# A change to a kernel

A Trainium2 kernel in raw Bass. Each change is traced through the code before it is run; then its result is given, and at the end why.

## The inputs

From the reference program:

~~~python
kernel_name = 'mk_gnn_preln_d4_gnn_r8_104db3'
~~~

The reference program's inputs, by name, type and shape:

~~~text
x: float32 [6250, 128]
src: int32 [106250]
dst: int32 [106250]
edge_weight: float32 [106250]
L0_gnn_Wq: float32 [128, 128]
L0_gnn_bq: float32 [128]
L0_gnn_Wk: float32 [128, 128]
L0_gnn_bk: float32 [128]
L0_gnn_Wv: float32 [128, 128]
L0_gnn_bv: float32 [128]
L0_gnn_Ws: float32 [128, 128]
L0_gnn_bs: float32 [128]
L0_gnn_Wg: float32 [384, 1]
L0_gnn_bg: float32 [1]
L0_gnn_gamma: float32 [128]
L0_gnn_beta: float32 [128]
L0_gnn_alpha: float32 []
L1_gnn_mlp_w1: float32 [256, 64]
L1_gnn_mlp_b1: float32 [64]
L1_gnn_mlp_w2: float32 [64, 1]
L1_gnn_mlp_b2: float32 [1]
L1_gnn_conv_w: float32 [128, 128]
L1_gnn_conv_b: float32 [128]
L2_gnn_W1: float32 [128, 128]
L2_gnn_b1: float32 [128]
L2_gnn_W2: float32 [128, 128]
L2_gnn_b2: float32 [128]
L3_gnn_W: float32 [4, 128, 32]
L3_gnn_a_l: float32 [4, 32, 1]
L3_gnn_a_r: float32 [4, 32, 1]
L3_gnn_bias: float32 [128]
~~~

## The kernel

This version passes the check below. Parts that the changes do not touch are left out, as marked.

~~~python
import concourse.bass as bass
from concourse import mybir
from contextlib import ExitStack
fp32 = mybir.dt.float32
bf16 = mybir.dt.bfloat16
i32 = mybir.dt.int32
ALU = mybir.AluOpType
ACT = mybir.ActivationFunctionType
AX = mybir.AxisListType.X
P = 128
N = 6250
E = 106250
F = 128
H = 4
D = F // H
# ... lines 16 to 19 left out
T = -(-E // (P * 32)) * 32
# ... lines 21 to 24 left out
GB = 7
GROUPS = NB // GB
DVE_TILES = 2
CH = 32
# ... lines 29 to 31 left out
SCALE = 1.0 / float(D) ** 0.5
assert NB % GB == 0 and T % CH == 0 and BATCHES % 2 == 0
class Chain:
    def __init__(self, eng, sem, start=0):
        self.eng, self.sem, self.start, self.n = eng, sem, start, 0
# ... lines 37 to 49 left out
def gnn_kernel(nc, a, out):
    ctx = ExitStack()
    def sb(name, shape, dt=fp32, where=None):
        return (where or ctx).enter_context(nc.sbuf_tensor(name, shape, dt))
    def ps(where, name, shape):
        return where.enter_context(nc.psum_tensor(name, shape, fp32))
    def sem(where, name):
        s = nc.alloc_semaphore(name)
        where.sems.append(s)
        return s
# ... lines 60 to 64 left out
    tab_b = dram("tab_b", [ROWS, F // 2])
    tab_row = dram("tab_row", [ROWS, F])
    tab_wh = dram("tab_wh", [ROWS, F + H])
    tab_er = dram("tab_er", [ROWS, H])
    spill = dram("spill", [P, T, F])
    src_lo = dram("src_lo", [1, EP])
    with ctx:
# ... lines 72 to 99 stand in the diff
            lo_i = sb("lo_i", [P, T], i32, cx)
            lo_f = sb("lo_f", [P, T], fp32, cx)
            s_in = sem(cx, "s_in")
            s_lo = sem(cx, "s_lo")
            s_lostored = sem(cx, "s_lostored")
            s_zero = sem(cx, "s_zero")
            s_pad = sem(cx, "s_pad")
# ... lines 107 to 113 left out
            pW = ps(cx, "pW", [P, 2, F])
            loads = [(w_of["in"][:, k * F:(k + 1) * F], a["L0_gnn_W" + c]) for k, c in enumerate("qvks")]
# ... lines 116 to 131 left out
            with nc.Block() as block:
                @block.sync
                def _(sp):
# ... lines 135 to 144 left out
                    for to, of in loads:
                        sp.dma_start(to, of).then_inc(s_ld, 16)
                    for k, name in enumerate(("L3_gnn_a_l", "L3_gnn_a_r")):
                        for h in range(H):
                            sp.dma_start(att[h * D:(h + 1) * D, k * H + h:k * H + h + 1], a[name][h]).then_inc(s_att, 16)
# ... lines 150 to 153 left out
                    sp.dma_start(src_lo.rearrange("o (p t) -> (o p) t", t=T), lo_f[:]).then_inc(s_lostored, 16)
                    sp.wait_ge(s_lostored, 16)
                    sp.wait_ge(s_ld, 16 * len(loads))
                    sp.wait_ge(s_att, 16 * 2 * H)
# ... lines 158 to 160 left out
                def _(pool):
# ... lines 162 to 165 left out
                    nc.gpsimd.memset(ident[:], 0.0).then_inc(s_io, 1)
                    pool.wait_ge(s_io, 2)
                    nc.gpsimd.affine_select(out=ident[:], in_=ident[:], compare_op=ALU.not_equal, fill=1.0,
                                            base=0, pattern=[[-1, P]], channel_multiplier=1).then_inc(s_io, 1)
                @block.vector
                def _(dve):
# ... lines 172 to 177 left out
                    nc.vector.memset(one[:], 1.0).then_inc(s_set, 1)
# ... lines 179 to 190 left out
                    nc.vector.tensor_copy(gatT[:], pW[:, 0, :]).then_inc(s_gatc, 1)
                    dve.wait_ge(s_wa, 1)
                    nc.vector.tensor_copy(w_of["gat"][:, F:F + 2 * H], pW[:, 1, 0:2 * H])
                @block.tensor
                def _(pe):
                    pe.wait_ge(s_ld, 16 * len(loads))
                    pe.wait_ge(s_io, 3)
                    nc.tensor.transpose(pW[:, 0, :], w_of["gat"][:, 0:F], ident[:]).then_inc(s_gatT, 1)
                    pe.wait_ge(s_gatc, 1)
                    pe.wait_ge(s_att, 16 * 2 * H)
                    nc.tensor.matmul(pW[:, 1, 0:2 * H], gatT[:], att[:], start=True, stop=True).then_inc(s_wa, 1)
        def onehot(dst, n, pI, tiles=TB):
# ... lines 203 to 205 left out
        def edge_pass():
            table, win = tab_ax, tab_b
            RW, WW = table.shape[1], win.shape[1]
            v0 = F // 2
            with Phase(nc) as cx:
                L = "l1_"
                rows = sb(L + "rows", [P, 2 * TB, RW], fp32, cx)
                hot = sb(L + "hot", [P, 2, TB, P], fp32, cx)
                hotT = sb(L + "hotT", [P, 2, TB, P], fp32, cx)
                winr = sb(L + "winr", [P, 2 * TB, WW], fp32, cx)
                pT = ps(cx, L + "pT", [P, TB, P])
                pI = ps(cx, L + "pI", [P, 4 * P])
                s_iota = sem(cx, L + "s_iota")
                pK = ps(cx, L + "pK", [P, 2, TB, max(WW, F // 2)])[:, :, :, 0:WW]
# ... lines 220 to 222 left out
                s_used = sem(cx, L + "s_used")
                s_hot = sem(cx, L + "s_hot")
                s_tr = sem(cx, L + "s_tr")
                s_hotT = sem(cx, L + "s_hotT")
# ... lines 227 to 250 left out
                with nc.Block() as block:
                    @block.sync
                    def _(sp):
# ... lines 254 to 258 left out
                        def load_windows(n):
                            b = n % 2
                            _, at = nc.values_load_multi_w_load_instructions(
# ... lines 262 to 264 left out
                            for u in range(TB):
                                sp.dma_start(winr[:, b * TB + u, :], win[bass.ds(at[u], P), :]).then_inc(s_win[b], 16)
# ... lines 267 to 279 left out
                    def _(pool):
                        pool.sem_inc(s_used, 2)
                        for n in range(BATCHES):
                            b = n % 2
                            pool.wait_ge(s_used, n + 1)
                            pool.wait_ge(s_spill[b], 16 * (n // 2 + 1))
                            for u in range(TB):
                                t = n * TB + u
                                nc.gpsimd.indirect_dma_start(
                                    rows[:, b * TB + u, :], None, table,
                                    bass.IndirectOffsetOnAxis(src_idx[:, t:t + 1], 0)).then_inc(s_rows[b], 16)
                    @block.tensor
                    def _(pe):
                        def turn(n, b):
                            pe.wait_ge(s_hot, n + 1)
                            for u in range(TB):
                                last = nc.tensor.transpose(pT[:, u, :], hot[:, b, u, :], ident[:])
                            last.then_inc(s_tr, 1)
                        def spread(n, b, i):
                            pe.wait_ge(s_win[b], i * (16 * TB) + 16 * TB)
                            pe.wait_ge(s_used, n + 1)
                            for u in range(TB):
                                last = nc.tensor.matmul(pK[:, b, u, :], hotT[:, b, u, :], winr[:, b * TB + u, :],
                                                        start=True, stop=True)
                            last.then_inc(s_dst, 1)
# ... lines 305 to 309 left out
                        def step(n, b, i):
                            pe.wait_ge(s_hotT, n + 1)
# ... lines 312 to 327 left out
                    def _(act_e):
                        def copy_turned(n, b):
                            act_e.wait_ge(s_tr, n + 2)
                            act_e.wait_ge(s_dst, n + 1)
                            nc.scalar.activation(hotT[:, b, 0:4, :], pT[:, 0:4, :], ACT.Copy)
                            nc.scalar.activation(hotT[:, b, 4:8, :], pT[:, 4:8, :], ACT.Copy).then_inc(s_hotT, 1)
                        copy_turned(0, 0)
                        with act_e.Fori(0, ROUNDS) as i:
                            for b in range(2):
                                n = i * 2 + b
                                act_e.wait_ge(s_pre, n + 3)
                                nc.scalar.activation(act[:, b], pre[:, b], ACT.Gelu).then_inc(s_act, 1)
                                copy_turned(n + 1, 1 - b)
                                act_e.wait_ge(s_logit, n + 1)
                                nc.scalar.activation(score[:, bass.ds(n * TB, TB)], logit[:, b], ACT.Sigmoid,
                                                     bias=col[:, 0:1]).then_inc(s_edge, 1)
                        act_e.wait_ge(s_dend, 2)
                        nc.scalar.activation(dinv[:], dinv[:], ACT.Sqrt).then_inc(s_sqrt, 1)
                    @block.vector
                    def _(dve):
                        nc.vector.tensor_copy(pI[:, 0:P], iota[:]).then_inc(s_iota, 1)
                        dve.wait_ge(s_iota, 1)
# ... lines 350 to 356 left out
                        dve.sem_inc(s_tr, 1)
                        onehot(hot[:, 0], 0, pI).then_inc(s_hot, 1)
                        def meet(n, b, i):
                            rb = rows[:, b * TB:(b + 1) * TB, :]
                            dve.wait_ge(s_tr, n + 1)
                            onehot(hot[:, 1 - b], n + 1, pI).then_inc(s_hot, 1)
                            dve.wait_ge(s_dst, n + 3)
                            dve.wait_ge(s_rows[b], i * (16 * TB) + 16 * TB)
                            nc.vector.tensor_tensor(pre[:, b], rb[:, :, 0:WW], pK[:, b], ALU.add).then_inc(s_pre, 1)
                        def mlp_out(n, b):
# ... lines 367 to 371 left out
                            nc.vector.tensor_reduce(logit[:, b], act[:, b], AX, ALU.add).then_inc(s_logit, 1)
                        def degree_operands(n, b):
# ... lines 374 to 377 left out
                            nc.vector.tensor_tensor(
                                hi[:, b, :, NB:2 * NB], pI[:, 0:NB].unsqueeze(1).to_broadcast([P, TB, NB]),
                                dhi[:, bass.ds(n * TB, TB)].unsqueeze(2).to_broadcast([P, TB, NB]),
                                ALU.is_equal).then_inc(s_count, 1)
                            dve.wait_ge(s_edge, n + 1)
                            dve.wait_ge(s_count, n + 1)
                            nc.vector.tensor_tensor(
                                hi[:, b, :, 0:NB], hi[:, b, :, NB:2 * NB],
                                score[:, bass.ds(n * TB, TB)].unsqueeze(2).to_broadcast([P, TB, NB]),
                                ALU.mult).then_inc(s_hi, 1)
# ... lines 388 to 396 left out
                        meet(BATCHES - 1, 1, ROUNDS - 1)
# ... lines 398 to 401 left out
                        nc.vector.tensor_scalar(dinv[:], pD[:], 1.0, None, ALU.add).then_inc(s_dend, 1)
                        dve.wait_ge(s_sqrt, 1)
                        nc.vector.reciprocal(dinv[:], dinv[:])
        def attend(layer):
            table, win = {0: (tab_qv, tab_k), 3: (tab_wh, tab_er)}[layer]
            RW, WW = table.shape[1], win.shape[1]
            v0 = {0: F, 3: 0}[layer]
            scale, eps = (SCALE, 0.0) if layer == 0 else (1.0, 1e-8)
# ... lines 410 to 423 stand in the diff
                wrow = sb(L + "wrow", [P, 2, G, F], fp32, cx)
                logit = sb(L + "logit", [P, 2, P], fp32, cx)
                dch = sb(L + "dch", [P, 2, P + 2], i32, cx)
                same = sb(L + "same", [P, P + 1], fp32, cx)
                brk = sb(L + "brk", [P, P + 1], fp32, cx)
                mk = sb(L + "mk", [P, 2 * CH], fp32, cx)
                link01 = sb(L + "link01", [P, 2, CH + 1], fp32, cx)
                linkbig = sb(L + "linkbig", [P, 2, CH + 1], fp32, cx)
                fw = sb(L + "fw", [P, P], fp32, cx)
                bwp = sb(L + "bwp", [P, CH - 1 + P], fp32, cx)
                ex = sb(L + "ex", [P, P + 1], fp32, cx)
                datM = sb(L + "datM", [P, CH + 1], fp32, cx)
                datD = sb(L + "datD", [P, CH + 1], fp32, cx)
                datB = sb(L + "datB", [P, CH + 1], fp32, cx)
                runF = sb(L + "runF", [P, CH + 1], fp32, cx)
                runB = sb(L + "runB", [P, CH + 1], fp32, cx)
                start = sb(L + "start", [P, CH], fp32, cx)
# ... lines 441 to 456 stand in the diff
                s_dst = sem(cx, L + "s_dst")
                s_part = sem(cx, L + "s_part")
                s_used = sem(cx, L + "s_used")
                s_marks = sem(cx, L + "s_marks")
                s_lg = sem(cx, L + "s_lg")
                s_diff = sem(cx, L + "s_diff")
                s_exp = sem(cx, L + "s_exp")
                s_soft = sem(cx, L + "s_soft")
                s_w = sem(cx, L + "s_w")
                s_wt = sem(cx, L + "s_wt")
                s_wrow = sem(cx, L + "s_wrow")
                s_square = sem(cx, L + "s_square")
                s_hotA = sem(cx, L + "s_hotA")
# ... lines 470 to 476 stand in the diff
                    s_ew = sem(cx, L + "s_ew")
                    s_lnc = sem(cx, L + "s_lnc")
                    s_lnw = sem(cx, L + "s_lnw")
                STEPS = NG + LAG
                PARTS = {0: 1, 3: 2}[layer]
                def added(g):
                    return 1 + G * (g + 1) + g // CG + 1
                with nc.Block() as block:
                    @block.sync
                    def _(sp):
                        if layer == 3:
                            sp.dma_start(lnw[:], a["ew_pt"]).then_inc(s_ew, 16)
                        def load_marks(c):
                            if c >= 2:
                                sp.wait_ge(s_marks, c - 1)
                            for h in range(H):
                                sp.dma_start(dch[h * CH:(h + 1) * CH, c % 2, :],
                                             bass.AP(tensor=a["dst_line"].tensor, offset=c * CH * P,
                                                     ap=[[P, CH], [1, P + 2]])).then_inc(s_dch[c % 2], 16)
                        for g in range(NG):
                            if g % CG == 0:
                                load_marks(g // CG)
                            if g * G % LOAD == 0:
                                _, at = nc.values_load_multi_w_load_instructions(
# ... lines 501 to 504 left out
                            for u in range(G):
                                sp.dma_start(winr[:, g % WR, u, :], win[bass.ds(at[g * G % LOAD + u], P), :]
                                             ).then_inc(s_win[g % WR], 16)
                    @block.gpsimd
                    def _(pool):
                        for g in range(NG):
                            if g >= R:
                                pool.wait_ge(s_wrow, g - R + 1)
                            for u in range(G):
                                t = g * G + u
                                nc.gpsimd.indirect_dma_start(
                                    rows[:, g % R, u, :], None, table,
                                    bass.IndirectOffsetOnAxis(src_idx[:, t:t + 1], 0)).then_inc(s_rows[g % R], 16)
                    @block.tensor
# ... lines 519 to 528 stand in the diff
                            pe.wait_ge(s_win[g % WR], 16 * G * (g // WR + 1))
                            if g >= 2:
                                pe.wait_ge(s_used, g - 1)
                            for u in range(G):
                                last = nc.tensor.matmul(pK[:, g % 2, u, :], hotT[:, g % 2, u, :], winr[:, g % WR, u, :],
                                                        start=True, stop=True)
                            last.then_inc(s_dst, 1)
                        def turn_logits(c):
                            pe.wait_ge(s_used, CG * (c + 1))
                            if c >= 1:
                                pe.wait_ge(s_diff, c)
                            nc.tensor.transpose(pL[:, 0:P], logit[:, c % 2, :], ident[:]).then_inc(s_lg, 1)
                        def turn_weights(c):
                            pe.wait_ge(s_w, c + 1)
                            if c >= 1:
                                pe.wait_ge(s_wrow, CG * c)
                                pe.wait_ge(s_add, added(CG * (c - 1)))
                            nc.tensor.transpose(pW[:, 0:P], ex[:, 0:P], ident[:])
                            nc.tensor.matmul(pW[:, P:P + 1], pick[:], fac[:, 1:2], start=True, stop=True
                                             ).then_inc(s_wt, 1)
                        def sum_up(g):
                            pe.wait_ge(s_hotA, g + 1)
                            pe.wait_ge(s_wrow, g + 1)
                            if g >= 2:
                                pe.wait_ge(s_add, added(g - 2))
                            for u in range(G):
# ... lines 555 to 638 stand in the diff
                                                           ALU.is_equal))
                            nc.vector.tensor_scalar(brk[:], same[:], 1.0, BIG, ALU.subtract, ALU.mult).then_inc(s_marks, 1)
                            nc.vector.tensor_reduce(mk[:, CH - 1:CH], same[:, 0:P], AX, ALU.min)
                            k.link(nc.vector.tensor_reduce(mk[:, 2 * CH - 1:2 * CH], same[:, 1:P + 1], AX, ALU.min))
                            nc.vector.transpose(link01[:, 0, 1:CH + 1], mk[:, 0:CH])
                            k.link(nc.vector.transpose(link01[:, 1, 0:CH], mk[:, CH:2 * CH]))
                            k.link(nc.vector.tensor_scalar(linkbig[:], link01[:], 1.0, BIG, ALU.subtract, ALU.mult))
                        def scan_forward(data, marks, links, dat, op0, op1, first):
                            k.link(nc.vector.tensor_tensor_scan(fw[:], marks[:, 0:P], data, first, op0, op1))
                            k.link(nc.vector.transpose(dat[:, 1:CH + 1], fw[:, P - CH:P]))
                            k.link(nc.vector.tensor_tensor_scan(runF[:], links[:, 0, :], dat[:], first, op0, op1))
                            k.link(nc.vector.transpose(start[:], runF[:, 0:CH]))
                            k.link(nc.vector.tensor_tensor_scan(fw[:], marks[:, 0:P], data, start[:, CH - 1:CH], op0, op1))
# ... lines 652 to 660 left out
                        def maxima(c):
# ... lines 662 to 666 left out
                            nc.vector.tensor_copy(datM[:, 0:1], runF[:, CH:CH + 1]).then_inc(s_diff, 1)
                        def weights_of(c):
# ... lines 669 to 673 left out
                            k.link(nc.vector.tensor_scalar(start[:, 0:1], runB[:, 0:1], eps, None, ALU.add))
                            nc.vector.tensor_copy(den[:], runF[:, CH:CH + 1])
                            if eps:
                                k.link(nc.vector.tensor_scalar(bw, bw, eps, None, ALU.add))
                            nc.vector.reciprocal(start[:, 1:2], start[:, 0:1])
                            k.link(nc.vector.reciprocal(bw, bw))
                            nc.vector.tensor_tensor(fac[:, 1:2], fac[:, 0:1], start[:, 1:2], ALU.mult)
                            nc.vector.tensor_tensor(ex[:, 0:P], ex[:, 0:P], bw, ALU.mult).then_inc(s_w, 1)
                        def weigh(g):
                            if g % CG == 0:
                                dve.wait_ge(s_wt, g // CG + 1)
                            if g >= 2:
                                dve.wait_ge(s_sum, g - 1)
                            t = g * G % CH
                            nc.vector.tensor_tensor(wrow[:, g % 2].rearrange("p t (h d) -> p t h d", d=D),
# ... lines 689 to 707 stand in the diff
                        nc.vector.memset(datB[:], -BIG)
                        nc.vector.memset(datM[:], 0.0)
                        nc.vector.memset(den[:], 0.0)
# ... lines 711 to 745 stand in the diff
                hot = sb(L + "hot", [P, 2, TB, P], fp32, cx)
                rows = sb(L + "rows", [P, 2 * TB, F], fp32, cx)
                wrow = sb(L + "wrow", [P, 2 * TB, F], fp32, cx)
                pA = ps(cx, L + "pA", [P, 2, TB, P])
                pI = ps(cx, L + "pI", [P, 4 * P])
                s_iota = sem(cx, L + "s_iota")
                s_rows = [sem(cx, L + f"s_rows{b}") for b in range(2)]
                s_hot = sem(cx, L + "s_hot")
                by_dve = DVE_TILES
                s_square = sem(cx, L + "s_square")
                s_hot_act = sem(cx, L + "s_hot_act")
                s_wrow = sem(cx, L + "s_wrow")
                s_sum = sem(cx, L + "s_sum")
                s_free = s_wrow
                s_add = sem(cx, L + "s_add")
# ... lines 761 to 778 left out
                def weigh(n, b):
                    half = slice(b * TB, (b + 1) * TB)
                    return nc.gpsimd.tensor_tensor(wrow[:, half, :], rows[:, half, :],
                                                   wedge[:, b].unsqueeze(2).to_broadcast([P, TB, F]), ALU.mult)
                with nc.Block() as block:
                    @block.gpsimd
                    def _(pool):
                        pool.sem_inc(s_wrow, 2)
                        with pool.Fori(0, ROUNDS) as i:
                            for b in range(2):
                                pool.wait_ge(s_wedge, i * 2 + b + 1)
                                pool.wait_ge(s_sum, i * 2 + b + 1)
                                pool.wait_ge(s_rows[b], 16)
                                pool.wait_ge(s_rows[b], i * 16 + 16)
                                weigh(i * 2 + b, b).then_inc(s_wrow, 1)
                    @block.sync
                    def _(sp):
                        with sp.Fori(0, ROUNDS) as i:
                            for b in range(2):
                                sp.wait_ge(s_free, i * 2 + b + 1)
                                sp.dma_start(rows[:, b * TB:(b + 1) * TB, :],
                                             spill[:, bass.ds((i * 2 + b) * TB, TB), :]).then_inc(s_rows[b], 16)
                    @block.tensor
                    def _(pe):
# ... lines 803 to 810 left out
                        def sum_up(n, b, i):
                            pe.wait_ge(s_hot, n + 1)
# ... lines 813 to 817 left out
                            last.then_inc(s_sum, 1)
# ... lines 819 to 830 left out
                    def _(act_e):
                        def hot_part(n, b):
                            act_e.wait_ge(s_sum, n + 1)
                            for u in range(by_dve, TB):
                                last = nc.scalar.activation(hot[:, b, u, :], iota[:], ACT.Square, scale=-1.0,
                                                            bias=local[:, bass.ds(n * TB + u, 1)])
                            last.then_inc(s_square, 1)
                            act_e.wait_ge(s_square, n + 1)
                            nc.scalar.activation(hot[:, b, by_dve:TB, :], hot[:, b, by_dve:TB, :], ACT.Relu,
                                                 scale=-1.0, bias=one[:]).then_inc(s_hot_act, 1)
# ... lines 841 to 844 left out
                        def hot_low(n, b, i, more):
                            act_e.wait_ge(s_line[b], i * 16 + 16)
                            act_e.wait_ge(s_look, n + 1)
                            nc.scalar.activation(hot_lo[:, b], line[:, b], ACT.Square, bias=minus_p[:]
                                                 ).then_inc(s_dist, 1)
                            act_e.wait_ge(s_dist, n + 1)
# ... lines 851 to 855 left out
                        act_e.sem_inc(s_look, 2)
# ... lines 857 to 864 left out
                    def _(dve):
                        regs = [dve.alloc_register(L + f"at{u}") for u in range(TB)]
                        def prepare(n, b):
                            dve.wait_ge(s_sum, n + 1)
                            onehot(hot[:, b, 0:by_dve, :], n, pI, by_dve).then_inc(s_hot, 1)
                            nc.vector.tensor_tensor(
                                hot_hi[:, b], pI[:, 0:NB].unsqueeze(1).to_broadcast([P, TB, NB]),
                                hi_f[:, bass.ds(n * TB, TB)].unsqueeze(2).to_broadcast([P, TB, NB]),
                                ALU.is_equal).then_inc(s_hi, 1)
# ... lines 874 to 879 left out
                            nc.vector.tensor_reduce(wedge[:, b], hot_hi[:, b], AX, ALU.add).then_inc(s_picked, 1)
                            dve.wait_ge(s_picked, n + 3)
                            nc.vector.tensor_tensor(wedge[:, b], wedge[:, b], score[:, bass.ds(n * TB, TB)],
                                                    ALU.mult).then_inc(s_wedge, 1)
                        def add_windows(n, b):
                            dve.load(regs, base[0:1, bass.ds(n * TB, TB)])
                            dve.wait_ge(s_sum, n + 3)
                            for u in range(TB):
                                at = dve.snap(regs[u], min_val=0, max_val=N)
                                dve.wait_ge(s_add, n * TB + u + 1)
                                nc.vector.tensor_tensor(acc[:, bass.ds(at, P)], acc[:, bass.ds(at, P)],
                                                        pA[:, b, u, :], ALU.add).then_inc(s_add, 1)
                        dve.sem_inc(s_sum, 2)
                        nc.vector.tensor_copy(pI[:, 0:P], iota[:]).then_inc(s_iota, 1)
# ... lines 894 to 912 left out
        def convolve(name):
            G, HOTS, R, LOAD = 4, 4, 8, 16
            NG = T // G
            with Phase(nc) as cx:
                L = name + "_"
                hot = sb(L + "hot", [P, HOTS, G, P], fp32, cx)
                rows = sb(L + "rows", [P, R, G, F], fp32, cx)
                pA = ps(cx, L + "pA", [P, HOTS, G, P])
                pI = ps(cx, L + "pI", [P, 4 * P])
                s_iota = sem(cx, L + "s_iota")
                s_rows = [sem(cx, L + f"s_rows{b}") for b in range(R)]
                s_hot = sem(cx, L + "s_hot")
                s_sum = sem(cx, L + "s_sum")
                s_add = sem(cx, L + "s_add")
                with nc.Block() as block:
# ... lines 928 to 949 left out
                    def _(dve):
# ... lines 951 to 962 left out
                        for g in range(NG):
                            if g + 2 < NG:
                                prepare(g + 2)
                            if g * G % LOAD == 0:
                                _, ats = nc.values_load_multi_w_load_instructions(
# ... lines 968 to 970 left out
                            for u in range(G):
                                t = g * G + u
                                at = ats[t % LOAD]
# ... lines 974 to 976 left out
        def node_phase(kind):
# ... lines 978 to 984 left out
            with Phase(nc) as cx:
# ... lines 986 to 1000 left out
                pA = ps(cx, L + "pA", [P, 8, P])
# ... lines 1002 to 1036 left out
                with nc.Block() as block:
# ... lines 1038 to 1079 left out
                    def _(ae):
# ... lines 1081 to 1085 left out
                        def normalise(to, of, k, which, func):
# ... lines 1087 to 1091 left out
                            for u in range(GB):
                                last = nc.scalar.activation(to[:, u, :], of[:, u, :], func, scale=rs[:, u:u + 1],
                                                            bias=nb[:, u:u + 1])
                            return last
                        def first(g, b):
# ... lines 1097 to 1104 left out
                        def second(g, b, i):
                            if cols:
# ... lines 1107 to 1110 left out
                                nc.scalar.activation(hT[:, 4 * P:GB * P].rearrange("p (u n) -> p u n", n=P),
                                                     pH[:, 4:GB, :], ACT.Copy).then_inc(s_hT, 1)
# ... lines 1113 to 1152 left out
                    def _(dve):
# ... lines 1154 to 1156 left out
                        def moments(c, of, k, which):
# ... lines 1158 to 1166 left out
                            nc.vector.tensor_scalar(rs, mv[:, :, 1], 1e-5, None, ALU.add).then_inc(s_var, 1)
# ... lines 1168 to 1171 left out
                        def first(g, b):
# ... lines 1173 to 1179 left out
                            if kind == "in":
                                nc.vector.tensor_scalar(x_new, xi, 0.0, None, ALU.add).then_inc(s_x, 1)
                                dve.wait_ge(s_x, g + 1)
                            if kind == "gate":
# ... lines 1184 to 1186 left out
                                nc.vector.tensor_reduce(z[:, 0, :], tmp[:], AX, ALU.add).then_inc(s_z, 1)
# ... lines 1188 to 1200 left out
                            if kind in ("gcn", "mid", "gat"):
                                to = hb[:, b] if kind == "mid" else tmp[:]
# ... lines 1203 to 1216 left out
                            if kind == "out":
                                nc.vector.tensor_tensor(xi, agg, over_blocks(row_of["out"][:]), ALU.add).then_inc(s_x, 1)
# ... lines 1219 to 1226 left out
                        def second(g, b, i):
# ... lines 1228 to 1233 left out
                            for u in range(GB):
                                dve.wait_ge(s_mm, g * GB + u + 1 + GB)
                                p = pG[:, u % RING, :]
                                mine = keep[:, bass.ds(g * GB + u, 1), :]
# ... lines 1238 to 1244 left out
                                elif kind in ("gcn", "mid"):
                                    last = nc.vector.tensor_scalar(mine, p[:, 0:F].unsqueeze(1),
                                                                   dinv[:, bass.ds(g * GB + (u + NB), 1)], None, ALU.mult)
# ... lines 1248 to 1250 left out
                        first(0, 0)
                        groups(dve, second)
        def scale_rows():
            with Phase(nc) as cx:
                s_sc = sem(cx, "sc_scaled")
                with nc.Block() as block:
                    @block.vector
                    def _(dve):
                        nc.vector.tensor_tensor(keep[:], keep[:], dinv[:, 0:NB].unsqueeze(2).to_broadcast([P, NB, F]),
# ... lines 1260 to 1270 stand in the diff
        convolve("sum3")
        node_phase("gat")
        attend(3)
        node_phase("out")
_WEIGHTS = ['L0_gnn_Wq', 'L0_gnn_bq', 'L0_gnn_Wk', 'L0_gnn_bk', 'L0_gnn_Wv', 'L0_gnn_bv', 'L0_gnn_Ws', 'L0_gnn_bs',
            'L0_gnn_Wg', 'L0_gnn_bg', 'L0_gnn_gamma', 'L0_gnn_beta', 'L0_gnn_alpha', 'L1_gnn_mlp_w1', 'L1_gnn_mlp_b1',
            'L1_gnn_mlp_w2', 'L1_gnn_mlp_b2', 'L1_gnn_conv_w', 'L1_gnn_conv_b', 'L2_gnn_W1', 'L2_gnn_b1', 'L2_gnn_W2',
# ... lines 1278 to 1305 left out
~~~

## The check

Each version is built for the chip and then run in the instruction-level simulator with its race detector on. The run must end, and the outputs must be finite and agree with the reference within bounds. A version can fail by a data race, a semaphore race, a deadlock, NaN or inf, wrong values, a read of memory that it has not written, or a refusal by the build. The simulator fills memory that was never written with NaN and refuses most reads of bytes that still belong to an earlier tile. The race detector takes semaphore waits and drains, with what follows from them, as order. Queue order serves between TensorE's matmuls and transposes, except in the row-tile case below; on another engine it does not order a compute instruction's write after an earlier compute instruction's read, whatever the distance. It also counts as data races, when nothing orders them, two engines on one PSUM bank and 32-partition quadrant, reads included; two matmuls from different row tiles of one tiling mode into one bank and quadrant; and two Pool instructions in which different Q7 cores both read or both write the same 16 partitions, the cores being counted from each operand's start partition. A wait on an engine's compute instruction covers its earlier compute instructions. Most reads of SBUF or PSUM bytes last written under another tensor's name are refused, padding included.

## Change 1, to the kernel above

~~~diff
--- before.py
+++ after.py
@@ -72,28 +72,28 @@
         x_nat = sb("x_nat", [P, NB, F])
         keep = sb("keep", [P, NB, F])
         acc = sb("acc", [P, ROWS])
-        score = sb("score", [P, T])
         local = sb("local", [P, T + TB])
         src_idx = sb("src_idx", [P, T], i32)
         base = sb("base", [1, T + TB], i32)
         iota = sb("iota", [P, P])
         ident = sb("ident", [P, P])
         dinv = sb("dinv", [P, 2 * NB])
-        w_of = {k: sb("w_" + k, [P, n]) for k, n in (("in", 4 * F), ("gate", 2 * F), ("gcn", F), ("mid", F),
-                                                     ("gat", F + 2 * H))}
-        b_in = sb("b_in", [P, 4 * F])
+        w_of = {k: sb("w_" + k, [P, n]) for k, n in (("gate", 2 * F), ("gcn", F), ("mid", F), ("gat", F + 2 * H))}
         b_gate = sb("b_gate", [P, 2 * F])
-        wg = sb("wg", [P, 3, F])
         wgs = sb("wgs", [P, 2, F])
-        att = sb("att", [P, 2 * H])
-        gatT = sb("gatT", [P, F])
         one = sb("one", [P, 1])
         minus_p = sb("minus_p", [P, 1])
         row_of = {k: sb("r_" + k, [P, F]) for k in ("gamma", "beta", "gcn", "mid", "gat", "out", "mlp")}
         col = sb("col", [P, 3])
+        first = ctx.enter_context(ExitStack())
+        w_of["in"] = sb("w_in", [P, 4 * F], fp32, first)
+        b_in = sb("b_in", [P, 4 * F], fp32, first)
         def bcast(v, n):
             return bass.AP(tensor=v.tensor, offset=v.offset, ap=[[0, P], [1, n]])
         with Phase(nc) as cx:
+            wg = sb("wg", [P, 3, F], fp32, cx)
+            att = sb("att", [P, 2 * H], fp32, cx)
+            gatT = sb("gatT", [P, F], fp32, cx)
             dst_pt = sb("dst_pt", [P, T], i32, cx)
             base_all = sb("base_all", [P, T], i32, cx)
             zero = sb("zero", [P, 2 * F], fp32, cx)
@@ -410,14 +410,15 @@
             G = 4
             NG = T // G
             CG = CH // G
-            LAG = CG + 2
-            R = LAG + 2
+            LAG = CG + 3
+            R = {0: LAG + 2, 3: LAG + 9}[layer]
+            HR = LAG + 2
             WR = 3
             LOAD = 8
             with Phase(nc) as cx:
                 L = f"l{layer}_"
                 rows = sb(L + "rows", [P, R, G, RW], fp32, cx)
-                hotS = sb(L + "hotS", [P, 2, G, P], fp32, cx)
+                hot = sb(L + "hot", [P, HR, G, P], bf16, cx)
                 hotT = sb(L + "hotT", [P, 2, G, P], fp32, cx)
                 winr = sb(L + "winr", [P, WR, G, WW], fp32, cx)
                 hotA = sb(L + "hotA", [P, 2, G, P], fp32, cx)
@@ -441,16 +442,16 @@
                 den = sb(L + "den", [P, 1], fp32, cx)
                 fac = sb(L + "fac", [P, 2], fp32, cx)
                 pick = sb(L + "pick", [P, P], fp32, cx)
-                pT = ps(cx, L + "pT", [P, G, P])
+                identb = sb(L + "identb", [P, P], bf16, cx)
+                pT = cx.enter_context(nc.psum_tensor(L + "pT", [P, 2, G, P], bf16))
                 pK = ps(cx, L + "pK", [P, 2, G, P])[:, :, :, 0:WW]
                 pA = ps(cx, L + "pA", [P, 2, G, P])
                 pL = ps(cx, L + "pL", [P, 4 * P])
                 pW = ps(cx, L + "pW", [P, 4 * P])
-                pI = ps(cx, L + "pI", [P, 4 * P])
                 s_rows = [sem(cx, L + f"s_rows{b}") for b in range(R)]
                 s_win = [sem(cx, L + f"s_win{b}") for b in range(WR)]
                 s_dch = [sem(cx, L + f"s_dch{b}") for b in range(2)]
-                s_iota = sem(cx, L + "s_iota")
+                s_ident = sem(cx, L + "s_ident")
                 s_hot = sem(cx, L + "s_hot")
                 s_tr = sem(cx, L + "s_tr")
                 s_hotT = sem(cx, L + "s_hotT")
@@ -470,7 +471,7 @@
                 s_sum = sem(cx, L + "s_sum")
                 s_add = sem(cx, L + "s_add")
                 if layer == 0:
-                    prod = sb(L + "prod", [P, 2, G, F], fp32, cx)
+                    prod = sb(L + "prod", [P, G, F], fp32, cx)
                 if layer == 3:
                     lin = sb(L + "lin", [P, 2, G, H], fp32, cx)
                     lnw = sb(L + "lnw", [P, T], fp32, cx)
@@ -519,10 +520,10 @@
                     def _(pe):
                         def turn(g):
                             pe.wait_ge(s_hot, g + 1)
-                            if g >= 1:
-                                pe.wait_ge(s_hotT, g)
+                            if g >= 2:
+                                pe.wait_ge(s_hotT, g - 1)
                             for u in range(G):
-                                last = nc.tensor.transpose(pT[:, u, :], hotS[:, g % 2, u, :], ident[:])
+                                last = nc.tensor.transpose(pT[:, g % 2, u, :], hot[:, g % HR, u, :], identb[:])
                             last.then_inc(s_tr, 1)
                         def spread(g):
                             pe.wait_ge(s_hotT, g + 1)
@@ -555,84 +556,94 @@
                                 last = nc.tensor.matmul(pA[:, g % 2, u, :], wrow[:, g % 2, u, :], hotA[:, g % 2, u, :],
                                                         start=True, stop=True)
                             last.then_inc(s_sum, 1)
+                        pe.wait_ge(s_ident, 1)
                         turn(0)
+                        turn(1)
+                        spread(0)
                         for s in range(STEPS):
                             c, j = s // CG - 1, s % CG
                             if 0 <= c < CT and j == 0:
                                 turn_logits(c)
-                            if s < NG:
-                                spread(s)
-                            if s + 1 < NG:
-                                turn(s + 1)
                             if s >= LAG:
                                 sum_up(s - LAG)
+                            if s + 2 < NG:
+                                turn(s + 2)
+                            if s + 1 < NG:
+                                spread(s + 1)
                             if 0 <= c < CT and j == 1:
                                 turn_weights(c)
                     @block.scalar
                     def _(act_e):
+                        def one_hot(g):
+                            if g >= HR:
+                                act_e.wait_ge(s_hotA, g - HR + 1)
+                            for u in range(G):
+                                t = g * G + u
+                                last = nc.scalar.activation(hot[:, g % HR, u, :], iota[:], ACT.Square, scale=-1.0,
+                                                            bias=local[:, t:t + 1])
+                            last.then_inc(s_square, 1)
+                            act_e.wait_ge(s_square, g + 1)
+                            nc.scalar.activation(hot[:, g % HR], hot[:, g % HR], ACT.Relu, scale=-1.0, bias=one[:]
+                                                 ).then_inc(s_hot, 1)
                         def copy_turned(g):
                             act_e.wait_ge(s_tr, g + 1)
                             if g >= 2:
                                 act_e.wait_ge(s_dst, g - 1)
-                            nc.scalar.activation(hotT[:, g % 2], pT[:], ACT.Copy).then_inc(s_hotT, 1)
-                        def hot_part(g):
+                            nc.scalar.activation(hotT[:, g % 2], pT[:, g % 2], ACT.Copy).then_inc(s_hotT, 1)
+                        def widen(g):
                             if g >= 2:
                                 act_e.wait_ge(s_sum, g - 1)
-                            for u in range(G):
-                                t = g * G + u
-                                last = nc.scalar.activation(hotA[:, g % 2, u, :], iota[:], ACT.Square, scale=-1.0,
-                                                            bias=local[:, t:t + 1])
-                            last.then_inc(s_square, 1)
-                            act_e.wait_ge(s_square, g + 1)
-                            nc.scalar.activation(hotA[:, g % 2], hotA[:, g % 2], ACT.Relu, scale=-1.0, bias=one[:]
-                                                 ).then_inc(s_hotA, 1)
+                            nc.scalar.activation(hotA[:, g % 2], hot[:, g % HR], ACT.Copy).then_inc(s_hotA, 1)
                         if layer == 3:
                             act_e.wait_ge(s_lnc, 1)
                             nc.scalar.activation(lnw[:], lnw[:], ACT.Ln).then_inc(s_lnw, 1)
+                        for g in range(3):
+                            one_hot(g)
                         copy_turned(0)
+                        copy_turned(1)
                         for s in range(STEPS):
                             c, j = s // CG - 1, s % CG
-                            if s + 1 < NG:
-                                copy_turned(s + 1)
+                            if s + 3 < NG:
+                                one_hot(s + 3)
+                            if LAG <= s + 2 < STEPS:
+                                widen(s + 2 - LAG)
+                            if s + 2 < NG:
+                                copy_turned(s + 2)
                             if 0 <= c < CT and j == 0:
                                 act_e.wait_ge(s_diff, c + 1)
                                 nc.scalar.activation(ex[:], ex[:], ACT.Exp, scale=scale).then_inc(s_exp, 1)
-                            if LAG <= s + 1 < STEPS:
-                                hot_part(s + 1 - LAG)
                     @block.vector
                     def _(dve):
                         k = Chain(dve, s_soft)
                         heads = logit[:].rearrange("p b (h t) -> p b t h", h=H)
                         weights = pW[:, 0:P].rearrange("p (h t) -> p t h", h=H)
                         bw = bwp[:, CH - 1:CH - 1 + P]
-                        def onehot_for(g):
-                            if g >= 2:
-                                dve.wait_ge(s_tr, g - 1)
-                            nc.vector.tensor_tensor(
-                                hotS[:, g % 2], pI[:, 0:P].unsqueeze(1).to_broadcast([P, G, P]),
-                                local[:, g * G:(g + 1) * G].unsqueeze(2).to_broadcast([P, G, P]), ALU.is_equal
-                            ).then_inc(s_hot, 1)
                         def meet(g):
-                            to = heads[:, g // CG % 2, g * G % CH:g * G % CH + G, :]
                             mine = rows[:, g % R]
                             dve.wait_ge(s_dst, g + 1)
                             dve.wait_ge(s_rows[g % R], 16 * G * (g // R + 1))
                             if layer == 0:
-                                nc.vector.tensor_tensor(prod[:, g % 2], mine[:, :, 0:F], pK[:, g % 2], ALU.mult
+                                if g >= 1:
+                                    dve.wait_ge(s_used, g)
+                                nc.vector.tensor_tensor(prod[:], mine[:, :, 0:F], pK[:, g % 2], ALU.mult
                                                         ).then_inc(s_part, 1)
-                                dve.wait_ge(s_part, g + 1)
-                                nc.vector.tensor_reduce(to, prod[:, g % 2].rearrange("p t (h d) -> p t h d", d=D), AX, ALU.add
-                                                        ).then_inc(s_used, 1)
                             if layer == 3:
                                 nc.vector.tensor_tensor(lin[:, g % 2], mine[:, :, F:F + H], pK[:, g % 2], ALU.add
                                                         ).then_inc(s_part, 1)
+                        def score(g):
+                            to = heads[:, g // CG % 2, g * G % CH:g * G % CH + G, :]
+                            if layer == 0:
+                                dve.wait_ge(s_part, g + 1)
+                                nc.vector.tensor_reduce(to, prod[:].rearrange("p t (h d) -> p t h d", d=D), AX, ALU.add
+                                                        ).then_inc(s_used, 1)
+                            if layer == 3:
                                 dve.wait_ge(s_part, 2 * g + 1)
-                                nc.vector.scalar_tensor_tensor(lin[:, g % 2], lin[:, g % 2], 0.2, lin[:, g % 2], ALU.mult, ALU.max
-                                                               ).then_inc(s_part, 1)
+                                nc.vector.scalar_tensor_tensor(lin[:, g % 2], lin[:, g % 2], 0.2, lin[:, g % 2],
+                                                               ALU.mult, ALU.max).then_inc(s_part, 1)
                                 dve.wait_ge(s_part, 2 * g + 2)
                                 nc.vector.tensor_tensor(
-                                    to, lin[:, g % 2], lnw[:, g * G:(g + 1) * G].unsqueeze(2).to_broadcast([P, G, H]), ALU.add
-                                ).then_inc(s_used, 1)
+                                    to, lin[:, g % 2], lnw[:, g * G:(g + 1) * G].unsqueeze(2).to_broadcast([P, G, H]),
+                                    ALU.add).then_inc(s_used, 1)
                         def mark_runs(c):
                             dve.wait_ge(s_dch[c % 2], 16 * H * (c // 2 + 1))
                             k.link(nc.vector.tensor_tensor(same[:], dch[:, c % 2, 0:P + 1], dch[:, c % 2, 1:P + 2],
@@ -689,19 +700,20 @@
                                                     rows[:, g % R, :, v0:v0 + F].rearrange("p t (h d) -> p t h d", d=D),
                                                     weights[:, t:t + G, :].unsqueeze(3).to_broadcast([P, G, H, D]),
                                                     ALU.mult).then_inc(s_wrow, 1)
-                        def add_windows(g):
+                        def add(g, u):
                             n = added(g - 1) if g else 1
-                            at = [ats[g * G % LOAD + u] for u in range(G)]
+                            at = ats[g * G % LOAD:g * G % LOAD + G]
                             if g % CG == 0:
-                                dve.wait_ge(s_add, n)
-                                nc.vector.tensor_tensor(acc[:, bass.ds(at[0], 1)], acc[:, bass.ds(at[0], 1)],
-                                                        pW[:, P:P + 1], ALU.mult).then_inc(s_add, 1)
+                                if u == 0:
+                                    dve.wait_ge(s_add, n)
+                                    nc.vector.tensor_tensor(acc[:, bass.ds(at[0], 1)], acc[:, bass.ds(at[0], 1)],
+                                                            pW[:, P:P + 1], ALU.mult).then_inc(s_add, 1)
                                 n += 1
-                            dve.wait_ge(s_sum, g + 1)
-                            for u in range(G):
-                                dve.wait_ge(s_add, n + u)
-                                nc.vector.tensor_tensor(acc[:, bass.ds(at[u], P)], acc[:, bass.ds(at[u], P)],
-                                                        pA[:, g % 2, u, :], ALU.add).then_inc(s_add, 1)
+                            if u == 0:
+                                dve.wait_ge(s_sum, g + 1)
+                            dve.wait_ge(s_add, n + u)
+                            nc.vector.tensor_tensor(acc[:, bass.ds(at[u], P)], acc[:, bass.ds(at[u], P)],
+                                                    pA[:, g % 2, u, :], ALU.add).then_inc(s_add, 1)
                         nc.vector.memset(mk[:], 0.0)
                         nc.vector.memset(link01[:], 0.0)
                         nc.vector.memset(bwp[:], 1.0)
@@ -711,35 +723,39 @@
                         nc.vector.tensor_copy(pick[:].rearrange("p (h t) -> p h t", t=CH),
                                               ident[:].rearrange("p (h t) -> p h t", t=CH)[:, :, CH - 1:CH]
                                               .to_broadcast([P, H, CH]))
-                        nc.vector.tensor_copy(pI[:, 0:P], iota[:]).then_inc(s_iota, 1)
-                        dve.wait_ge(s_iota, 1)
+                        nc.vector.tensor_copy(identb[:], ident[:]).then_inc(s_ident, 1)
                         if layer == 3:
                             dve.wait_ge(s_ew, 16)
                             nc.vector.tensor_scalar(lnw[:], lnw[:], 1e-8, None, ALU.max).then_inc(s_lnc, 1)
                             dve.wait_ge(s_lnw, 1)
-                        onehot_for(0)
                         for s in range(STEPS):
-                            c, j = s // CG - 1, s % CG
-                            if s + 1 < NG:
-                                onehot_for(s + 1)
+                            c, j, g = s // CG - 1, s % CG, s - LAG
                             if s == 1:
                                 nc.vector.memset(acc[:], 0.0).then_inc(s_add, 1)
-                            if s >= LAG and (s - LAG) * G % LOAD == 0:
+                            if g >= 0 and g * G % LOAD == 0:
                                 _, ats = nc.values_load_multi_w_load_instructions(
-                                    base[0:1, (s - LAG) * G:(s - LAG) * G + LOAD], engines=[dve.engine],
+                                    base[0:1, g * G:g * G + LOAD], engines=[dve.engine],
                                     min_val=0, max_val=N, skip_runtime_bounds_check_because="base holds nodes")
+                            if s < NG:
+                                meet(s)
+                            if g >= 0:
+                                add(g, 0)
+                            if s < NG:
+                                score(s)
+                            if g >= 0:
+                                add(g, 1)
                             if 0 <= c < CT and j == 0:
                                 maxima(c)
                             if 0 <= c < CT and j == 1:
                                 weights_of(c)
-                            if s < NG:
-                                meet(s)
                             if j == CG - 3 and s < NG:
                                 mark_runs(s // CG)
-                            if LAG <= s + 1 < STEPS:
-                                weigh(s + 1 - LAG)
-                            if s >= LAG:
-                                add_windows(s - LAG)
+                            if g >= 0:
+                                add(g, 2)
+                            if LAG <= s + 2 < STEPS:
+                                weigh(s + 2 - LAG)
+                            if g >= 0:
+                                add(g, 3)
         def aggregate(name):
             with Phase(nc) as cx:
                 L = name + "_"
@@ -1260,11 +1276,15 @@
                                                 ALU.mult).then_inc(s_sc, 1)
                         dve.wait_ge(s_sc, 1)
         node_phase("in")
+        first.close()
         attend(0)
         node_phase("gate")
+        middle = ctx.enter_context(ExitStack())
+        score = sb("score", [P, T], fp32, middle)
         edge_pass()
         scale_rows()
         aggregate("sum1")
+        middle.close()
         node_phase("gcn")
         convolve("sum2")
         node_phase("mid")
~~~

### Trace

1. Hunks in order.
 - Allocation: `score`, `wg`, `att`, `gatT` leave the outer list; `w_of["in"]` and `b_in` go on the stack `first`; `wg`, `att`, `gatT` belong to the first Phase.
 - attend constants: LAG = CG + 3, R per layer, HR; `hotS` fp32 [P,2,G,P] becomes `hot` bf16 [P,HR,G,P].
 - PSUM: `pT` becomes bf16 [P,2,G,P], `pI` goes, `identb` and `s_ident` come, `s_iota` goes.
 - `prod` loses its two slots.
 - TensorE: `turn` uses `pT[:, g % 2]` and waits `s_hotT` at g - 1; turns run two ahead, spreads one ahead.
 - ScalarE: `one_hot` and `widen` replace `hot_part`; `copy_turned` reads `pT[:, g % 2]`.
 - VectorE: `onehot_for` goes; `meet` and `score` split; `add(g, u)` replaces `add_windows`; the step order changes.
 - Top level: `first.close()`, and a `middle` stack that holds `score`.

2. Numbers. T = ceil(106250/4096)*32 = 26*32 = 832. G = 4, NG = 208, CG = 8, LAG = 11, HR = 13, R = 13 for layer 0 and 20 for layer 3, STEPS = 219.

3. PSUM sizes per partition. `pT`: 2*4*128*2 bytes = 2048, one bank in all. `pK`: 4096 bytes, each half one bank. `pA`: the same. `pL` and `pW`: one each. The total is 7 banks, so it fits. The two `pK` halves are separate banks, and so are the two `pA` halves; the two `pT` halves are 1024 bytes each inside one bank. This makes the weaker wait in `turn` the place to test.

4. Question: can a `turn` write one half of `pT` while `copy_turned` reads the other? The writer is `nc.tensor.transpose(pT[:, g % 2, u, :], ...)`, with increment `s_tr`. The reader is `nc.scalar.activation(hotT[:, g % 2], pT[:, g % 2], ACT.Copy)`, with increment `s_hotT`.
 First trips on TensorE: `pe.wait_ge(s_ident, 1)`, then turn(0) with `s_hot` >= 1, then turn(1) with `s_hot` >= 2 and no `s_hotT` wait since g < 2, then spread(0), which waits `s_hotT` >= 1.
 ScalarE: one_hot(0), one_hot(1), one_hot(2), then copy_turned(0), which waits `s_tr` >= 1.
 turn(1) is held only by one_hot(1), which precedes copy_turned(0) on ScalarE. copy_turned(0) is held only by turn(0). Nothing orders turn(1) against copy_turned(0), and both touch all 128 partitions of one bank.

5. Middle trip, to see whether the steady loop has an order. At TensorE step s = 20: sum_up(9), turn(22), spread(21). turn(22) waits `s_hot` >= 23 and `s_hotT` >= 21, the latter meaning copy_turned(20). The previous step's spread(20) also waits `s_hotT` >= 21.
 The reader next to it, copy_turned(21), waits `s_tr` >= 22 (turn(21), issued at TensorE step 19) and `s_dst` >= 20 (spread(19), step 18). So copy_turned(21) may start as soon as turn(21) ends, and turn(22) may be in flight then.
 Does `s_hot` >= 23 carry the order? one_hot(22) is at ScalarE step 19, ahead of copy_turned(21) in that same step, so it does not. Does sum_up(9) carry it? It waits `s_hotA` >= 10, from widen(9) at ScalarE step 18, also earlier; `s_wrow` >= 10 from VectorE step 18; and `s_add` at added(7), from VectorE step 18. VectorE at step 18 needs `s_dst` >= 19 only. None reaches copy_turned(21).
 The pair is unordered. The Trainium skill's PSUM page says that a TensorE write and a ScalarE read in one bank and quadrant collide even at disjoint columns, without any stall in hardware. The check counts that as a data race.

6. Last trip: turn(207) at s = 205 waits `s_hotT` >= 206; copy_turned(206) is again free to overlap it. The removed wait, `s_hotT` >= g, was exactly the one that held turn(g) behind copy_turned(g - 1).

7. Are the new transposes legal? Input, identity and output are all bf16; the PSUM page says that transposes write the input dtype. Each output run is 128 two-byte elements starting at a multiple of 256 bytes, so pairs are aligned words. ScalarE may read any dtype from PSUM. In bf16, the square of a small integer distance is 0 or at least 1, and Relu(1 - x) leaves exact 0 and 1. Values are sound. `identb` is written by VectorE and waited for through `s_ident`.

8. `hot` slots: one_hot(13) rewrites slot 0 after `s_hotA` >= 1, widen(0); turn(0)'s read was covered by copy_turned(0)'s wait on `s_tr`. widen(g) reads `hot` nine steps later, after copy_turned(g) waited for turn(g), itself behind `s_hot`. These close.

9. `prod` single: meet(g) waits `s_used` >= g, the increment of score(g - 1), which read it; score(g) waits `s_part` >= g + 1. `pK`: spread(g) waits `s_used` >= g - 1. `rows`: the gather for slot g % R waits `s_wrow` >= g - R + 1, after weigh read it. No race there.

10. Deadlock trial at step 8c + 9. VectorE does add(g,0), which needs sum_up at the start of the same TensorE step, then weights_of(c), then weigh(8c), which waits `s_wt`. TensorE reaches turn_weights(c) after spread(8c + 10), which needs `s_used` >= 8c + 9, given by score(8c + 8) one step before, and copy_turned(8c + 10) at ScalarE step 8c + 8. ScalarE's Exp there needs maxima(c), at VectorE step 8c + 8. widen(s - 9) at ScalarE step s needs sum_up(s - 11), the first thing in that TensorE step apart from turn_logits. No cycle appears.

11. Space and names. Shared tensors come to about 96 KB (with `ROWS` near 6400, its line left out), the layer 0 phase to about 94 KB, of which `rows` is 13*4*256*4 = 53248 if tab_qv rows are 2F; the sum is well under 208 KiB. Layer 3 is smaller. The inner function `score` hides the tensor only inside attend's VectorE block. The Phase lines and the later readers of `b_in` are left out.

12. Weighing. The slot, deadlock and legality checks closed on printed waits. The `pT` pair did not: turn(1) against copy_turned(0) in the first step of attend(0), and every later turn(g) against copy_turned(g - 1), lie in one bank with no semaphore between them. This holds in every schedule as a missing order, ahead of any wrong value. The forecast is that the race detector stops the version on the `pT` bank.

Verdict before the run: it fails with a data race (chance of passing: 4 in 100).

### Result

The version failed with a data race.

~~~text
PsumBankConflict: PSUM bank conflict (core 0): Activation READ(l0_pT) and the earlier PE WRITE(l0_pT) both use PSUM bank 0, partitions 0-31, and nothing orders them: the earlier instruction is PE instruction #108 and engine Activation is only synchronized with PE instructions through #104.
Prior Instruction I-9919 :  PE Matmult out=[dt.bfloat16@l0_pT_set+896:[[1024, 128], [1, 128]]] in=[dt.bfloat16@l0_identb_set:[[128, 128], [1, 128]], dt.bfloat16@l0_hot_set+896:[[6656, 128], [1, 128]]] start_tensor_calc=True stop_tensor_calc=True is_transpose=True tile_size=(128, 128) tile_position=(0, 0)  update:S[l0_s_tr]++1
Current Instruction I-14290 : ACT Activation wait:S[l0_s_tr]>=1 out=[dt.float32@l0_hotT_set:[[1024, 128], [1, 512]]] in=[dt.bfloat16@l0_pT_set:[[1024, 128], [1, 512]], 0, 1, 0] func=ActivationFunctionType.Copy  update:S[l0_s_hotT]++1
~~~

## Trying a fix

Steps 4 and 5 found this: PE #108, the write at `l0_pT_set+896` (1024 plus 896 being past one row, it is slot 1's or 0's last tile), is unordered against the ACT read waiting only `S[l0_s_tr]>=1`. Both bf16 halves share bank 0, so each half needs its own bank.

~~~diff
--- before.py
+++ after.py
@@ -444,5 +444,5 @@
                 pick = sb(L + "pick", [P, P], fp32, cx)
                 identb = sb(L + "identb", [P, P], bf16, cx)
-                pT = cx.enter_context(nc.psum_tensor(L + "pT", [P, 2, G, P], bf16))
+                pT = cx.enter_context(nc.psum_tensor(L + "pT", [P, 2, 2 * G, P], bf16))[:, :, 0:G, :]
                 pK = ps(cx, L + "pK", [P, 2, G, P])[:, :, :, 0:WW]
                 pA = ps(cx, L + "pA", [P, 2, G, P])
~~~

Each half now spans 2*4*128*2 = 2048 bytes, one bank, so turn(1) and copy_turned(0) use different banks, while `s_hotT` >= g - 1 still guards reuse. `pT`, `pK` and `pA` take two banks each, `pL` and `pW` one: all 8, as before the change when `pI` held one. The lost `s_iota` wait on VectorE is covered through `s_ident`, the turn, the copy and `s_dst`. Left-out waits and later phases never yet run remain the risk. Chance of passing: 86 in 100.

The patched version passed the check.

The run confirms that two-bank `pT` halves and `s_hotT` >= g - 1 suffice under the check; the patched version was not run on a chip. It cures the fault, adds no wait and keeps the change whole, giving up the bank freed from `pI`. The first try's "slot 1's or 0's last tile" is false: 896 = 512 + 3·128 lies inside the 1024-element row, so it is slot 1's last tile, written by turn(1).

## Why change 1 failed

The deciding rule is bank × quadrant, whatever the columns, from the Trainium skill's PSUM page. Before the change `pT` was also one bank, but `pe.wait_ge(s_hotT, g)` held each turn behind the previous copy. That page measures a TensorE write against a ScalarE read there as `PSUM_COLLISION` with wrong data, so a chip would be harmed whenever the two overlap in time (not run).

The trace in hindsight. The forecast was right, by the true cause. Steps 4 and 5 decided it, for the first trip and for the steady loop.

Step 5 is false in "VectorE at step 18 needs `s_dst` >= 19 only": it also waits `s_rows`, `s_used`, `s_part`, `s_add` and `s_sum` >= 8. None of these reaches copy_turned(21), so the finding stands. Step 6 is false in "exactly the one": in the old order spread(g - 1) came before turn(g) on TensorE and waited `s_hotT` >= g as well, so the change lost this order both by the weaker wait and by moving the turns ahead of the spreads. Step 8 is false in "nine steps later": copy_turned(g) runs at ScalarE step g - 2 and widen(g) at g + 9, eleven steps apart.

Step 11 rested on left-out lines for `ROWS` and the width of tab_qv. The pass of the patched version agrees with the conclusions of steps 7 to 10 under the check; no second fault was named.

To carry over. When a PSUM tile is split into slots and a wait is relaxed by one trip, check that each slot has its own 2 KiB bank, or that the accesses to the slots are still ordered or lie in different quadrants: a narrower dtype can put both slots in one bank, where unordered accesses of two engines to one quadrant conflict even at disjoint columns.
